# A change to a kernel

A Trainium2 kernel in raw Bass. Each change is traced through the code before it is run; then its result is given, and at the end why.

## The inputs

From the reference program:

~~~python
kernel_name = 'mk_gps_d1_gnn_r32_c95ee0'
~~~

The reference program's inputs, by name, type and shape:

~~~text
x: float32 [625, 256]
src: int32 [20000]
dst: int32 [20000]
L0_gnn_Wq: float32 [256, 256]
L0_gnn_bq: float32 [256]
L0_gnn_Wk: float32 [256, 256]
L0_gnn_bk: float32 [256]
L0_gnn_Wv: float32 [256, 256]
L0_gnn_bv: float32 [256]
L0_gnn_Wskip: float32 [256, 256]
L0_gnn_bskip: float32 [256]
L0_gnn_gamma: float32 [256]
L0_gnn_beta_ln: float32 [256]
L0_mix_w_qkv: float32 [1536, 256]
L0_mix_w_out: float32 [256, 512]
L0_mix_b_out: float32 [256]
L0_ffn_ln1_w: float32 [256]
L0_ffn_ln2_w: float32 [256]
L0_ffn_wq: float32 [256, 256]
L0_ffn_wk: float32 [128, 256]
L0_ffn_wv: float32 [128, 256]
L0_ffn_wo: float32 [256, 256]
L0_ffn_router_w: float32 [8, 256]
L0_ffn_w1: float32 [8, 682, 256]
L0_ffn_w2: float32 [8, 256, 682]
L0_ffn_w3: float32 [8, 682, 256]
~~~

## The kernel

This version passes the check below. Parts that the changes do not touch are left out, as marked.

~~~python
import numpy as np
import concourse.bass as bass
from concourse import mybir
from contextlib import ExitStack
fp32 = mybir.dt.float32
bf16 = mybir.dt.bfloat16
fp16 = mybir.dt.float16
i32 = mybir.dt.int32
u32 = mybir.dt.uint32
ALU = mybir.AluOpType
ACT = mybir.ActivationFunctionType
AX = mybir.AxisListType
N, D = 625, 256
NT, TP = 5, 125
KC = D // 128
# ... lines 16 to 19 left out
NG = ET // EG
# ... lines 21 to 23 left out
NE, HID = 8, 682
HH = HID // 2
HC = 3
# ... lines 27 to 40 stand in the diff
            return ctx.enter_context(nc.sbuf_tensor(name, shape, dt))
        def sem(name):
            return ctx.enter_context(nc.semaphore(name))
# ... lines 44 to 52 left out
        NLATE = 5
        late_flat = W13[:, NE - NLATE:NE, :, :].rearrange("p e k n -> p (e k n)")
# ... lines 55 to 57 left out
        X = late_flat[0:TP, 6624:7904].rearrange("p (i n) -> p i n", i=NT)
        cnt = late_flat[0:TP, 7904:11029].rearrange("p (i n) -> p i n", i=NT)
        edgesg = late_flat[0:NG, 7904:7904 + EG * TP].bitcast(i32)
# ... lines 61 to 68 stand in the diff
        rope = CM[0:TP, 1250:1890].rearrange("p (k i c) -> p k i c", k=2, i=NT)
        yat = CM[0:TP, 1890:2402].rearrange("p (u n) -> p u n", u=2)
# ... lines 71 to 82 stand in the diff
        QKV_MEM = sb("QKV_MEM", [128, 3140])
# ... lines 84 to 91 stand in the diff
        srcf = ER[0:TP, 160:320]
        dstrel = ER[0:TP, 320:1120].rearrange("p (b t) -> p b t", b=NT)
        dsti = ER[0:TP, 1120:1280].bitcast(i32)
        srci = ER[0:TP, 1280:1440].bitcast(i32)
        iota16 = ER[0:TP, 1440:1756].bitcast(fp16)[:, 0:N]
        xnT = sb("xnT", [128, KC, N])
# ... lines 98 to 103 stand in the diff
        bqk = sb("bqk", [128, 4])
        ln2r = sb("ln2r", [TP, D])
        ln2 = ln2r[:, :]
        cf = sb("cf", [128, 128 + 160])
# ... lines 108 to 113 stand in the diff
        identb = cbf[0:TP, 256:256 + TP]
        causal = cbf[0:TP, 384:384 + TP]
        powm = sb("powm", [TP, 80])
        st = sb("st", [TP, NT, 6])
        mv = sb("mv", [TP, NT, 2])
        v_eps = sb("v_eps", [TP, 2 * NT])
        rstd = sb("rstd", [TP, 2 * NT])
# ... lines 121 to 125 left out
        crow = sb("crow", [1, 512])
        rr = sb("rr", [1, 920])
        rangei = sb("rangei", [1, 2, NT], i32)
        mn = sb("mn", [TP, 20])
        den = sb("den", [TP, 20])
        rd = sb("rd", [TP, 4])
        mn2 = sb("mn2", [TP, 20])
# ... lines 133 to 145 stand in the diff
            sem(n) for n in ("var1", "rstd1", "xn_done", "xnT_ps", "xnT_done"))
        bq_scaled, qk_ps, qk_done, vs_ps, vs_copied, vs_done = (
            sem(n) for n in ("bq_scaled", "qk_ps", "qk_done", "vs_ps", "vs_copied", "vs_done"))
        gmm_done, gmm_ps, range_done = sem("gmm_done"), sem("gmm_ps"), sem("range_done")
# ... lines 150 to 160 left out
        h_done, hT_ps, hT_done, qkv_ps, qkr_done, vc_done, qkT_ps, qkT_done, qkr_used = (
            sem(n) for n in ("h_done", "hT_ps", "hT_done", "qkv_ps", "qkr_done", "vc_done", "qkT_ps",
                             "qkT_done", "qkr_used"))
        qkv_used = sem("qkv_used")
        S2_ps, max2_done, exp2_done, ET_ps, ET_done, AV2_done, y_done, O2_used = (
            sem(n) for n in ("S2_ps", "max2_done", "exp2_done", "ET_ps", "ET_done", "AV2_done",
                             "y_done", "O2_used"))
# ... lines 168 to 184 stand in the diff
            sp.dma_start(X, x.rearrange("(i p) c -> p i c", p=TP)).then_inc(ld_x, 16)
            sp.dma_start(cf[:, :], c_f32).then_inc(ld_const, 16)
            sp.dma_start(edgesg, edge_groups).then_inc(ld_edges, 16)
            sp.dma_start(crow[:, :], c_row).then_inc(ld_edges, 16)
# ... lines 189 to 200 left out
            sp.dma_start(rope, c_rope).then_inc(ld_const, 16)
            sp.dma_start(wqkv, w_ffn_qkv).then_inc(ld_ffn, 16)
            sp.dma_start(wo[:, :, :], w_ffn_o).then_inc(ld_ffn, 16)
            sp.dma_start(wr[:, :, :], w_router).then_inc(ld_ffn, 16)
# ... lines 205 to 215 stand in the diff
            sp.wait_ge(M2_done, 1)
            for e in range(NE):
                for j in range(2):
                    sp.dma_start(W2[:, e, HC * j:HC * j + 2, :],
                                 w2[e, HH * j:HH * j + 256, :].rearrange("(k p) d -> p k d", p=128)
# ... lines 221 to 242 stand in the diff
            def link(ins):
                steps[0] += 1
                ins.then_inc(link_pool, 1)
# ... lines 246 to 254 stand in the diff
            nc.gpsimd.tensor_scalar(bqk[:, 0:2], bqk[:, 0:2], -1.0 / 8.0, 0.0, ALU.mult, ALU.add).then_inc(bq_scaled, 1)
            pool.wait_ge(wmean_done, 1)
            wk3 = wkv.rearrange("p k (h c) -> p (k h) c", c=C)
            nc.gpsimd.tensor_tensor(wk3, wk3, wmean[:, :].unsqueeze(2).to_broadcast([128, 32, C]),
                                    ALU.subtract).then_inc(wkv_centred, 1)
# ... lines 260 to 278 left out
            for i in range(NT):
                kk = kvc[0:TP, i, 0:512].rearrange("p (h c) -> p h c", c=C)
                nc.gpsimd.tensor_tensor(kk, kk, rkv[:, i, :].unsqueeze(2).to_broadcast([TP, MH, C]),
                                        ALU.mult).then_inc(kv_normed, 1)
            mask(NT - 1)
            pool.wait_ge(varg, 1)
# ... lines 285 to 315 stand in the diff
                act.wait_ge(xnT_ps, i + 1)
                nc.scalar.copy(xnT[:, :, i * TP:(i + 1) * TP],
                               ps[:, i % 2, 0:256].rearrange("p (k n) -> p k n", k=KC)[:, :, 0:TP]).then_inc(xnT_done, 1)
            act.wait_ge(bq_scaled, 1)
            for j in range(8):
                m, (a, b) = j // 2, HALVES[j % 2]
                act.wait_ge(qk_ps, j + 1)
                nc.scalar.activation(gqkT[:, m, a:b], ps[:, 2 + j % 4, 0:b - a], ACT.Identity,
                                     bias=bqk[:, m:m + 1], scale=-0.125 if m < 2 else 1.0).then_inc(qk_done, 1)
# ... lines 325 to 393 left out
            def ffn_ET(n):
# ... lines 395 to 398 left out
                nc.scalar.copy(AT[:, n % 2, 0:i + 1, :],
                               flat(4)[0:TP, 0:640].rearrange("p (j n) -> p j n", j=NT)[:, 0:i + 1, 0:TP]).then_inc(ET_done, 1)
            def ffn_yT(i):
# ... lines 402 to 407 stand in the diff
                if n >= 3:
                    act.wait_ge(ET_ps, n - 2)
                w = TP * (i + 1)
                nc.scalar.activation(E[:, n % 3, 0:w], flat(2 * (n % 2))[0:TP, 0:w], ACT.Exp,
                                     bias=mn2[:, n:n + 1], scale=1.0,
# ... lines 413 to 430 stand in the diff
            def silu(s, j):
# ... lines 432 to 434 left out
                nc.scalar.activation(sl[:, j, :], ps[:, 2 * j, 0:HH], ACT.Silu).then_inc(silu_done, 1)
            def hT_copy(s, j):
# ... lines 437 to 443 stand in the diff
            silu(0, 1)
            with act.Fori(0, iters) as m:
# ... lines 446 to 454 left out
        def _(pe):
            def two_transposes(bank, rows, src_parts=TP):
                for k in range(KC):
                    ins = nc.tensor.transpose(ps[:, bank, 128 * k:128 * k + src_parts],
                                              rows[:, 128 * k:128 * (k + 1)], ident[0:src_parts, 0:src_parts])
                return ins
# ... lines 461 to 486 left out
            def zeros(start):
                nc.tensor.matmul(big, zero16[:, 0:128], zero16, start=start, stop=not start)
                return nc.tensor.matmul(small, zero16[:, 0:128], zero16[:, 0:N - 512], start=start, stop=not start)
# ... lines 490 to 507 left out
            def mix_kv(i):
                if i >= 2:
                    pe.wait_ge(sq_done, i - 1)
                for j in range(2):
                    for k in range(KC):
                        ins = nc.tensor.matmul(ps[0:TP, 2 + 2 * (i % 2) + j, :], xnT[:, k, i * TP:(i + 1) * TP],
# ... lines 514 to 520 stand in the diff
                    pe.wait_ge(vs_copied, i - 1)
                for k in range(KC):
# ... lines 523 to 647 left out
            def ffn_T(n):
# ... lines 649 to 654 stand in the diff
                ins.then_inc(ET_ps, 1)
# ... lines 656 to 664 left out
            def ffn_yT(i):
                pe.wait_ge(y_done, i + 1)
                if i:
                    pe.wait_ge(x2_done, i)
                two_transposes(7, yat[:, i % 2, :]).then_inc(yT_ps, 1)
            def ffn_wo(i):
                pe.wait_ge(yT_done, i + 1)
                if i:
                    pe.wait_ge(x2_done, i)
                for k in range(KC):
# ... lines 675 to 680 stand in the diff
                    pe.wait_ge(exp2_done, n - 1)
# ... lines 682 to 700 left out
                if n >= 2:
# ... lines 702 to 740 stand in the diff
                for g in range(2):
                    for k in range(KC):
# ... lines 743 to 767 left out
            pe.wait_ge(x2_done, NT)
            pe.wait_ge(ld_w, 16 * (NE - NLATE))
# ... lines 770 to 783 stand in the diff
                    e = expert(s)
# ... lines 785 to 791 stand in the diff
                    down(s - 1, e_last)
            gT(2 * iters, 0)
            down(2 * iters, expert(2 * iters))
        @block.vector
        def _(dve):
            steps = [0]
            def link(ins):
                steps[0] += 1
                ins.then_inc(link_dve, 1)
                dve.wait_ge(link_dve, steps[0])
# ... lines 802 to 855 left out
            for b in range(NT):
                first = dve.value_load(rangei[0:1, 0, b:b + 1], min_val=0, max_val=NG - 1)
                last = dve.value_load(rangei[0:1, 1, b:b + 1], min_val=1, max_val=NG)
                with dve.Fori(first, last) as gi:
                    done = dve.snap(seq, min_val=0, max_val=NT * ET)
                    r = ring[:, bass.ds(dve.snap(slot, min_val=0, max_val=SLOTS - 1), 1), :, :].rearrange("p a k n -> p (a k) n")
                    for k in range(EG):
# ... lines 863 to 865 left out
                        nc.vector.tensor_scalar(r[:, k, 640:768], iota16[:, 0:128],
                                                dstrel[:, b, bass.ds(EG * gi + k, 1)], None,
                                                ALU.is_equal).then_inc(oh_built, 1)
# ... lines 869 to 871 left out
# ... lines 872 to 878 stand in the diff
                                                  1.0 / N, None, ALU.mult)
# ... lines 880 to 884 left out
            def gnn_weigh(n):
                dve.wait_ge(exp_done, n + 1)
                nc.vector.tensor_tensor_reduce(out=E[:, n % 3, :], in0=E[:, n % 3, :], in1=cnt[:, n // 4, :], scale=1.0,
                                               scalar=0.0, op0=ALU.mult, op1=ALU.add,
                                               accum_out=den[:, n:n + 1]).then_inc(A_done, 1)
# ... lines 890 to 958 left out
            def ffn_y(i):
# ... lines 960 to 962 left out
                nc.vector.tensor_tensor(yat[:, i % 2, :].rearrange("p (h c) -> p h c", c=C),
                                        ps[0:TP, 6, 0:256].rearrange("p (h c) -> p h c", c=C),
                                        rd[:, :].unsqueeze(2).to_broadcast([TP, H, C]), ALU.mult).then_inc(y_done, 1)
                dve.wait_ge(y_done, i + 1)
                dve.sem_inc(O2_used, 1)
# ... lines 968 to 1080 stand in the diff
        return w.T.reshape(k // 128, 128, n).transpose(1, 0, 2)
# ... lines 1082 to 1090 left out
    ident = np.eye(128, dtype=np.float32)
    c_f32 = np.zeros((128, 288), np.float32)
# ... lines 1093 to 1099 stand in the diff
    c_bf[:, 0:128] = r[:, None] < r[None, :]
# ... lines 1101 to 1106 left out
    c_rope = np.stack([np.concatenate([cos, cos], 1), np.concatenate([-sin, sin], 1)])
    c_row = np.zeros((1, 512), np.float32)
# ... lines 1109 to 1115 left out
    return dict(
# ... lines 1117 to 1133 left out
        c_f32=c_f32,
        c_bf16=c_bf.astype(bf),
# ... lines 1136 to 1141 stand in the diff
    from concourse.bass_utils import run_bass_kernel_spmd as _run
# ... lines 1143 to 1149 left out
~~~

## The check

Each version is built for the chip and then run in the instruction-level simulator with its race detector on. The run must end, and the outputs must be finite and agree with the reference within bounds. A version can fail by a data race, a semaphore race, a deadlock, NaN or inf, wrong values, a read of memory that it has not written, or a refusal by the build. The simulator fills memory that was never written with NaN and refuses most reads of bytes that still belong to an earlier tile.

## Change 1, to the kernel above

~~~diff
--- before.py
+++ after.py
@@ -27,14 +27,17 @@
 HCW = (128, 128, HH - 256)
 MAXB = 17
 NB = MAXB + 1
+CAP = 640
+RW = D + 2
+XROWS = NE * CAP + 128
 EPS = 1e-5
 EPS_RMS = 1e-6
 BIG = 1e30
 def build(nc, x, edge_groups, edge_src, edge_dst, w_gnn, b_gnn_qk, b_gnn_vs, w_mix_kv, w_mix_q,
           w_mix_out, rows, w_ffn_qkv, w_ffn_o, ln1_col, w_router, w13, w2, c_f32, c_bf16, c_iota,
-          c_rope, c_row, out):
-    xg = nc.dram_tensor("xg_scratch", (NB * 128, D), fp32, kind="Internal").ap()
-    yg = nc.dram_tensor("yg_scratch", (MAXB * 128, D), fp32, kind="Internal").ap()
+          c_rope, c_row, c_pad, out):
+    xg = nc.dram_tensor("xg_scratch", (XROWS, RW), fp32, kind="Internal").ap()
+    acc = nc.dram_tensor("acc_scratch", (N + 128, D), fp32, kind="Internal").ap()
     ctx = ExitStack()
     with ctx:
         def sb(name, shape, dt=fp32):
@@ -61,8 +64,8 @@
         dbd = late_flat[:, 11029:11541].rearrange("p (e n) -> p e n", e=4)
         bvs = late_flat[0:TP, 11541:12053]
         M2 = late_flat[:, 12053:12565].rearrange("p (k n) -> p k n", k=KC)
-        zrow = late_flat[:, 12565:12821]
-        rowv = late_flat[0:TP, 12821:13589].rearrange("p (k n) -> p k n", k=3)
+        pad = late_flat[:, 12565:12565 + RW]
+        rowv = late_flat[0:TP, 12823:13591].rearrange("p (k n) -> p k n", k=3)
         gamma, beta, bout = (rowv[:, k, :] for k in range(3))
         CM = sb("CM", [128, 4352])
         AT = CM[0:TP, 0:1250].rearrange("p (u j n) -> p u j n", u=2, j=NT)
@@ -71,12 +74,11 @@
         yT = CM[:, 2402:2902].rearrange("p (u k n) -> p u k n", u=2, k=KC)
         wqkv = CM[:, 2902:3926].rearrange("p (k n) -> p k n", k=KC)
         zero16 = CM[:, 3926:4182].bitcast(fp16)
-        xblk = CM[:, 0:512].rearrange("p (u n) -> p u n", u=2)
-        xTb = CM[:, 512:1024].rearrange("p (u k n) -> p u k n", u=2, k=KC)
-        gb = CM[:, 1024:1024 + 4 * HH].rearrange("p (u j n) -> p u j n", u=2, j=2)
-        hTb = CM[:, 2390:2390 + 768].rearrange("p (j k n) -> p j k n", j=2, k=HC)
-        yb = CM[:, 3158:3158 + 512].rearrange("p (u n) -> p u n", u=2)
-        sl = CM[:, 3670:3670 + 2 * HH].rearrange("p (j n) -> p j n", j=2)
+        xblk = CM[:, 0:2 * RW].rearrange("p (u n) -> p u n", u=2)
+        xTb = CM[:, 516:1028].rearrange("p (u k n) -> p u k n", u=2, k=KC)
+        gb = CM[:, 1028:1028 + 4 * HH].rearrange("p (u j n) -> p u j n", u=2, j=2)
+        hTb = CM[:, 2392:2392 + 768].rearrange("p (j k n) -> p j k n", j=2, k=HC)
+        sl = CM[:, 3160:3160 + 2 * HH].rearrange("p (j n) -> p j n", j=2)
         NEARLY = 3
         ring = W13[:, 0:NEARLY, :, :].rearrange("p e k n -> p (e k n)")[0:TP, 0:SLOTS * EG * 384].bitcast(fp16)
         ring = ring.rearrange("p (s k n) -> p s k n", s=SLOTS, k=EG)
@@ -84,8 +86,7 @@
         QKT = QKV_MEM[:, 0:1875].rearrange("p (m n) -> p m n", m=3)
         Vc = QKV_MEM[0:TP, 1875:1875 + 640].rearrange("p (i n) -> p i n", i=NT)
         qkr = QKV_MEM[0:TP, 2515:2515 + 384]
-        Y1 = QKV_MEM[0:TP, 0:1280].rearrange("p (i n) -> p i n", i=NT)
-        Y2 = QKV_MEM[0:TP, 1280:2560].rearrange("p (i n) -> p i n", i=NT)
+        yb = QKV_MEM[:, 0:512].rearrange("p (u n) -> p u n", u=2)
         ER = sb("ER", [128, 1888])
         E = ER[0:TP, 0:1875].rearrange("p (s n) -> p s n", s=3)
         dstf = ER[0:TP, 0:160]
@@ -98,6 +99,7 @@
         xn = sb("xn", [TP, NT, D])
         x1 = sb("x1", [TP, NT, D])
         hrow = sb("hrow", [TP, NT, D])
+        rowbuf = hrow[:, :, :].rearrange("p i n -> p (i n)")[:, 0:4 * RW].rearrange("p (u k n) -> p u k n", u=2, k=2)
         wo = sb("wo", [128, KC, D])
         wr = sb("wr", [128, KC, NE])
         ln1c = sb("ln1c", [128, KC])
@@ -108,6 +110,8 @@
         ident = cf[:, 0:128]
         iota8 = cf[0:TP, 128:136]
         thr = cf[0:TP, 136:141]
+        ids = cf[0:TP, 141:146]
+        region = cf[0:TP, 146:154]
         cbf = sb("cbf", [128, 4 * 128], bf16)
         tri = cbf[0:TP, 0:TP]
         ones = cbf[0:TP, 128:128 + TP]
@@ -133,13 +137,16 @@
         den2 = sb("den2", [TP, 20])
         rt = sb("rt", [TP, 864])
         rti = sb("rti", [TP, 64], u32)
-        blki = sb("blki", [1, 32], i32)
+        blki = sb("blki", [1, 2 * NB + 4], i32)
+        slot_w = sb("slot_w", [128, 2])
+        slot_id = sb("slot_id", [128, 2], i32)
         ps = ctx.enter_context(nc.psum_tensor("ps", [128, 8, 512], fp32))
         def flat(b, n=1024):
             return ps[:, b:b + (n + 511) // 512, :].rearrange("p b n -> p (b n)")[:, 0:n]
         ld_x, ld_const, ld_edges, ld_gnn, ld_mix, ld_ffn, ld_rows = (
             sem(n) for n in ("ld_x", "ld_const", "ld_edges", "ld_gnn", "ld_mix", "ld_ffn", "ld_rows"))
-        ld_w, ld_late, xg_zeroed = sem("ld_w"), sem("ld_late"), sem("xg_zeroed")
+        ld_w, ld_late, xg_emptied = sem("ld_w"), sem("ld_late"), sem("xg_emptied")
+        ld_pad, acc_emptied, acc_stored = sem("ld_pad"), sem("acc_emptied"), sem("acc_stored")
         link_dve, link_pool = sem("link_dve"), sem("link_pool")
         consts_set = sem("consts_set")
         var1, rstd1, xn_done, xnT_ps, xnT_done = (
@@ -168,17 +175,23 @@
         yT_ps, yT_done, wo_ps, x2_done = (sem(n) for n in ("yT_ps", "yT_done", "wo_ps", "x2_done"))
         ms3, r3, flat_done, flatT_ps, flatT_done, logit_ps = (
             sem(n) for n in ("ms3", "r3", "flat_done", "flatT_ps", "flatT_done", "logit_ps"))
-        rmax_done, rexp_done, sel_done, rank_ps, blk_done, slot_done, scattered = (
-            sem(n) for n in ("rmax_done", "rexp_done", "sel_done", "rank_ps", "blk_done", "slot_done",
-                             "scattered"))
+        rmax_done, rexp_done, sel_done, rank_ps, rank_used, blk_done, slot_done, scattered = (
+            sem(n) for n in ("rmax_done", "rexp_done", "sel_done", "rank_ps", "rank_used", "blk_done",
+                             "slot_done", "scattered"))
         xblk_ld = [sem("xblk_ld0"), sem("xblk_ld1")]
-        y_stored, last_y_stored, y_free = sem("y_stored"), sem("last_y_stored"), sem("y_free")
+        y_added, last_y_added, y_free = sem("y_added"), sem("last_y_added"), sem("y_free")
         mxT_ps, mxT_done, ab_ps, silu_done, g_done, gT_ps, gT_copied, y_ps, y_copied = (
             sem(n) for n in ("mxT_ps", "mxT_done", "ab_ps", "silu_done", "g_done", "gT_ps",
                              "gT_copied", "y_ps", "y_copied"))
-        y_gathered, out_done, out_stored = sem("y_gathered"), sem("out_done"), sem("out_stored")
+        res_done, meta_done, out_stored = sem("res_done"), sem("meta_done"), sem("out_stored")
         block = ctx.enter_context(nc.Block())
         MIX_OUT = (9, 11, 13, 15, 17)
+        FT_BANK = (5, 5, 7, 0, 2)
+        LG_BANK = (5, 5, 1, 1, 3)
+        def R(i, a, n):
+            return rt[:, 64 * (i + 1) + a:64 * (i + 1) + a + n]
+        def sel_of(i):
+            return rt[:, 840 + 4 * i:844 + 4 * i].bitcast(bf16)
         HALVES = ((0, 313), (313, 625))
         @block.sync
         def _(sp):
@@ -205,11 +218,11 @@
             sp.dma_start(ln1c[:, :], ln1_col).then_inc(ld_ffn, 16)
             for e in range(NEARLY, NE - NLATE):
                 sp.dma_start(W13[:, e, :, :], w13[:, e, :, :]).then_inc(ld_w, 16)
-            sp.wait_ge(consts_set, 3)
-            sp.dma_start(xg.rearrange("(p j) c -> p j c", p=128),
-                         zrow.unsqueeze(1).to_broadcast([128, NB, D])).then_inc(xg_zeroed, 16)
-            sp.dma_start(yg.rearrange("(p j) c -> p j c", p=128),
-                         zrow.unsqueeze(1).to_broadcast([128, MAXB, D])).then_inc(xg_zeroed, 16)
+            sp.dma_start(pad, c_pad).then_inc(ld_pad, 16)
+            sp.wait_ge(ld_pad, 16)
+            sp.dma_start(xg.rearrange("(j p) c -> p j c", p=128),
+                         pad.unsqueeze(1).to_broadcast([128, XROWS // 128, RW])).then_inc(xg_emptied, 16)
+            sp.dma_start(acc[N:N + 128, :], pad[:, 0:D]).then_inc(acc_emptied, 16)
             sp.wait_ge(cnt_ps, NT)
             for e in range(NEARLY):
                 sp.dma_start(W13[:, e, :, :], w13[:, e, :, :]).then_inc(ld_w, 16)
@@ -221,22 +234,31 @@
                                  ).then_inc(ld_late, 16)
                     sp.dma_start(W2[0:HCW[2], e, HC * j + 2, :],
                                  w2[e, HH * j + 256:HH * (j + 1), :]).then_inc(ld_late, 16)
+            sp.wait_ge(xg_emptied, 16)
+            sp.wait_ge(acc_emptied, 16)
             sp.wait_ge(var2, 1)
             for e in range(NE - NLATE, NE):
                 sp.dma_start(W13[:, e, :, :], w13[:, e, :, :]).then_inc(ld_late, 16)
+            for i in range(NT):
+                sp.wait_ge(res_done, i + 1)
+                sp.dma_start(acc[i * TP:(i + 1) * TP, :], x1[:, i, :]).then_inc(acc_stored, 16)
+            def rows_of(s):
+                return sp.value_load(blki[0:1, bass.ds(s + NB, 1)], min_val=0, max_val=NE * CAP)
+            sp.wait_ge(blk_done, 1)
+            iters = sp.value_load(blki[0:1, 2 * NB:2 * NB + 1], min_val=1, max_val=(MAXB - 1) // 2)
+            first, second = rows_of(0), rows_of(1)
             sp.wait_ge(scattered, 16 * 2 * NT)
-            sp.wait_ge(blk_done, 1)
-            iters = sp.value_load(blki[0:1, NB:NB + 1], min_val=1, max_val=(MAXB - 1) // 2)
-            sp.dma_start(xblk[:, 0, :], xg[0:128, :]).then_inc(xblk_ld[0], 16)
-            sp.dma_start(xblk[:, 1, :], xg[128:256, :]).then_inc(xblk_ld[1], 16)
+            sp.dma_start(xblk[:, 0, :], xg[bass.ds(first, 128), :]).then_inc(xblk_ld[0], 16)
+            sp.dma_start(xblk[:, 1, :], xg[bass.ds(second, 128), :]).then_inc(xblk_ld[1], 16)
             with sp.Fori(0, iters) as m:
                 for u, s in ((0, 2 * m + 1), (1, 2 * m + 2)):
+                    row = rows_of(s + 1)
                     sp.wait_ge(mxT_ps, s)
-                    sp.dma_start(xblk[:, u, :], xg[bass.ds(s * 128 + 128, 128), :]).then_inc(xblk_ld[u], 16)
-            for i in range(NT):
-                sp.wait_ge(out_done, i + 1)
-                sp.dma_start(out.rearrange("(i p) c -> p i c", p=TP)[:, i, :], x1[:, i, :]).then_inc(out_stored, 16)
-            sp.wait_ge(out_stored, 16 * NT)
+                    sp.wait_ge(meta_done, s)
+                    sp.dma_start(xblk[:, u, :], xg[bass.ds(row, 128), :]).then_inc(xblk_ld[u], 16)
+            sp.wait_ge(last_y_added, 16)
+            sp.dma_start(out, acc[0:N, :]).then_inc(out_stored, 16)
+            sp.wait_ge(out_stored, 16)
         @block.gpsimd
         def _(pool):
             steps = [0]
@@ -246,9 +268,8 @@
                 pool.wait_ge(link_pool, steps[0])
             nc.gpsimd.memset(powm[:, :], -0.5).then_inc(consts_set, 1)
             nc.gpsimd.memset(zero16, 0.0).then_inc(consts_set, 1)
-            nc.gpsimd.memset(zrow, 0.0).then_inc(consts_set, 1)
             nc.gpsimd.memset(dbd, 0.0).then_inc(consts_set, 1)
-            pool.wait_ge(consts_set, 4)
+            pool.wait_ge(consts_set, 3)
             pool.wait_ge(var1, 1)
             nc.gpsimd.tensor_tensor(rstd[:, 0:NT], v_eps[:, 0:NT], powm[:, 0:NT], ALU.pow).then_inc(rstd1, 1)
             pool.wait_ge(ld_gnn, 48)
@@ -285,31 +306,38 @@
             nc.gpsimd.tensor_tensor(rstd[:, 0:NT], v_eps[:, 0:NT], powm[:, 0:NT], ALU.pow).then_inc(rstdg, 1)
             pool.wait_ge(var2, 1)
             nc.gpsimd.tensor_tensor(rstd[:, :], v_eps[:, :], powm[:, 0:2 * NT], ALU.pow).then_inc(r2, 1)
-            pool.wait_ge(ms3, 1)
-            nc.gpsimd.tensor_tensor(rstd[:, 0:NT], v_eps[:, 0:NT], powm[:, 0:NT], ALU.pow).then_inc(r3, 1)
-            pool.wait_ge(slot_done, 1)
-            pool.wait_ge(xg_zeroed, 32)
-            for k in range(2):
-                for i in range(NT):
+            def scatter(i):
+                pool.wait_ge(slot_done, i + 1)
+                pool.wait_ge(xg_emptied, 16)
+                for k in range(2):
                     nc.gpsimd.indirect_dma_start(
-                        xg, bass.IndirectOffsetOnAxis(rti[:, 40 + 5 * k + i:41 + 5 * k + i], 0),
-                        hrow[:, i, :], None).then_inc(scattered, 16)
+                        xg, bass.IndirectOffsetOnAxis(rti[:, 40 + 2 * i + k:41 + 2 * i + k], 0),
+                        rowbuf[:, i % 2, k, :], None).then_inc(scattered, 16)
+            for i in range(NT):
+                pool.wait_ge(ms3, i + 1)
+                nc.gpsimd.tensor_tensor(rstd[:, i:i + 1], v_eps[:, i:i + 1], powm[:, i:i + 1], ALU.pow).then_inc(r3, 1)
+                if i:
+                    scatter(i - 1)
+                if i < NT - 1:
+                    nc.gpsimd.tensor_tensor(x1[:, i, :], x1[:, i, :], xn[:, i, :], ALU.add).then_inc(res_done, 1)
+            scatter(NT - 1)
+            nc.gpsimd.tensor_tensor(x1[:, NT - 1, :], x1[:, NT - 1, :], xn[:, NT - 1, :], ALU.add).then_inc(res_done, 1)
             pool.wait_ge(blk_done, 1)
-            iters = pool.value_load(blki[0:1, NB:NB + 1], min_val=1, max_val=(MAXB - 1) // 2)
+            iters = pool.value_load(blki[0:1, 2 * NB:2 * NB + 1], min_val=1, max_val=(MAXB - 1) // 2)
+            def add_rows(u):
+                pool.wait_ge(acc_stored, 16 * NT)
+                pool.wait_ge(acc_emptied, 16)
+                return nc.gpsimd.indirect_dma_start(
+                    acc, bass.IndirectOffsetOnAxis(slot_id[:, u:u + 1], 0), yb[:, u, :], None,
+                    compute_op=ALU.add)
             with pool.Fori(0, iters) as m:
                 for u, s in ((0, 2 * m), (1, 2 * m + 1)):
                     pool.wait_ge(y_copied, s + 2)
-                    pool.dma_start(yg[bass.ds(s * 128, 128), :], yb[:, u, :]).then_inc(y_stored, 16)
-                    pool.wait_ge(y_stored, 16 * s + 16)
+                    add_rows(u).then_inc(y_added, 16)
+                    pool.wait_ge(y_added, 16 * s + 16)
                     pool.sem_inc(y_free, 1)
             pool.wait_ge(y_copied, 2 * iters + 2)
-            pool.dma_start(yg[bass.ds(iters * 256, 128), :], yb[:, 0, :]).then_inc(last_y_stored, 16)
-            pool.wait_ge(last_y_stored, 16)
-            for i in range(NT):
-                for k, Y in ((0, Y1), (1, Y2)):
-                    nc.gpsimd.indirect_dma_start(
-                        Y[:, i, :], None, yg,
-                        bass.IndirectOffsetOnAxis(rti[:, 40 + 5 * k + i:41 + 5 * k + i], 0)).then_inc(y_gathered, 16)
+            add_rows(0).then_inc(last_y_added, 16)
         @block.scalar
         def _(act):
             for i in range(NT):
@@ -402,6 +430,14 @@
                 act.wait_ge(yT_ps, i + 1)
                 nc.scalar.copy(yT[:, i % 2, :, :],
                                ps[:, 7, 0:256].rearrange("p (k n) -> p k n", k=KC)[:, :, 0:TP]).then_inc(yT_done, 1)
+            def flatT_copy(i):
+                act.wait_ge(flatT_ps, i + 1)
+                nc.scalar.copy(xnT[:, :, i * TP:(i + 1) * TP],
+                               ps[:, FT_BANK[i], 0:256].rearrange("p (k n) -> p k n", k=KC)[:, :, 0:TP]).then_inc(flatT_done, 1)
+            def router_exp(i):
+                act.wait_ge(rmax_done, i + 1)
+                nc.scalar.activation(R(i, 16, 8), R(i, 8, 8), ACT.Exp, bias=R(i, 52, 1),
+                                     accum_out=R(i, 53, 1)).then_inc(rexp_done, 1)
             for n in range(20):
                 i = n // 4
                 act.wait_ge(max2_done, n + 1)
@@ -413,18 +449,20 @@
                                      accum_out=den2[:, n:n + 1]).then_inc(exp2_done, 1)
                 if n >= 2:
                     ffn_ET(n - 2)
-                if n % 4 == 3 and 7 <= n < 19:
+                if n % 4 == 3 and n >= 7:
                     ffn_yT(i - 1)
+                if n % 4 == 2 and n >= 10:
+                    flatT_copy(i - 2)
+                if n % 4 == 0 and n >= 12:
+                    router_exp(i - 3)
             ffn_ET(18)
-            ffn_yT(3)
             ffn_ET(19)
-            ffn_yT(NT - 1)
-            for i in range(NT):
-                act.wait_ge(flatT_ps, i + 1)
-                nc.scalar.copy(xnT[:, :, i * TP:(i + 1) * TP],
-                               ps[:, i % 2, 0:256].rearrange("p (k n) -> p k n", k=KC)[:, :, 0:TP]).then_inc(flatT_done, 1)
-            act.wait_ge(rmax_done, 1)
-            nc.scalar.activation(rt[:, 64:104], rt[:, 64:104], ACT.Exp).then_inc(rexp_done, 1)
+            router_exp(2)
+            flatT_copy(3)
+            ffn_yT(4)
+            router_exp(3)
+            flatT_copy(4)
+            router_exp(4)
             def xT_copy(s, u):
                 act.wait_ge(mxT_ps, s + 1)
                 nc.scalar.copy(xTb[:, u, :, :], ps[:, 7, 0:256].rearrange("p (k n) -> p k n", k=KC)).then_inc(mxT_done, 1)
@@ -437,7 +475,7 @@
                 act.wait_ge(gT_ps, 2 * s + j + 1)
                 nc.scalar.copy(hTb[:, j, :, :], ps[:, 4 + j, 0:384].rearrange("p (k n) -> p k n", k=HC)).then_inc(gT_copied, 1)
             act.wait_ge(blk_done, 1)
-            iters = act.value_load(blki[0:1, NB:NB + 1], min_val=1, max_val=(MAXB - 1) // 2)
+            iters = act.value_load(blki[0:1, 2 * NB:2 * NB + 1], min_val=1, max_val=(MAXB - 1) // 2)
             xT_copy(0, 0)
             silu(0, 0)
             xT_copy(1, 1)
@@ -514,7 +552,7 @@
                                                wkv[:, k, 512 * j:512 * (j + 1)], start=(k == 0), stop=(k == KC - 1))
                 ins.then_inc(kv_ps, 1)
             pe.wait_ge(range_done, 1)
-            pe.wait_ge(consts_set, 4)
+            pe.wait_ge(consts_set, 3)
             count(0)
             for i in range(NT):
                 if i >= 2:
@@ -649,6 +687,8 @@
                 pe.wait_ge(exp2_done, n + 1)
                 if n >= 1:
                     pe.wait_ge(ET_done, n)
+                if n == 16:
+                    pe.wait_ge(rank_used, 2)
                 for j in range(n // 4 + 1):
                     ins = nc.tensor.transpose(flat(4)[0:TP, 128 * j:128 * j + TP], E[:, n % 3, TP * j:TP * (j + 1)],
                                               ident[0:TP, 0:TP])
@@ -675,6 +715,27 @@
                     ins = nc.tensor.matmul(ps[0:TP, 7, 256:512], yT[:, i % 2, k, :], wo[:, k, :],
                                            start=(k == 0), stop=(k == KC - 1))
                 ins.then_inc(wo_ps, 1)
+            def flatT(i):
+                pe.wait_ge(flat_done, i + 1)
+                two_transposes(FT_BANK[i], rowbuf[:, i % 2, 0, :]).then_inc(flatT_ps, 1)
+            def logits(i):
+                pe.wait_ge(flatT_done, i + 1)
+                if i:
+                    pe.wait_ge(rank_used, i)
+                for k in range(KC):
+                    ins = nc.tensor.matmul(ps[0:TP, LG_BANK[i], 256:256 + NE], xnT[:, k, i * TP:(i + 1) * TP],
+                                           wr[:, k, :], start=(k == 0), stop=(k == KC - 1))
+                ins.then_inc(logit_ps, 1)
+            def rank(i):
+                pe.wait_ge(sel_done, i + 1)
+                for j in range(i + 1):
+                    ins = nc.tensor.matmul(ps[0:TP, LG_BANK[i], 272:272 + NE], tri if j == i else ones, sel_of(j),
+                                           start=(j == 0), stop=(j == i))
+                if i == NT - 1:
+                    for j in range(NT):
+                        ins = nc.tensor.matmul(ps[0:TP, LG_BANK[i], 288:288 + NE], ones, sel_of(j), start=(j == 0),
+                                               stop=(j == NT - 1))
+                ins.then_inc(rank_ps, 1)
             for n in range(20):
                 i, h = n // 4, n % 4
                 if n >= 2:
@@ -702,39 +763,32 @@
                     ffn_T(n - 2)
                 if n >= 3:
                     ffn_AV(n - 3)
+                if n >= 12 and h == 0:
+                    rank(i - 3)
+                if n >= 11 and h == 3:
+                    logits(i - 2)
+                if n >= 10 and h == 2:
+                    flatT(i - 2)
+                if n >= 7 and h == 3:
+                    ffn_yT(i - 1)
                 if n >= 8 and h == 0:
-                    ffn_yT(i - 2)
-                if n >= 8 and h == 2:
                     ffn_wo(i - 2)
             ffn_T(18)
             ffn_AV(17)
+            logits(2)
+            ffn_wo(3)
             ffn_T(19)
-            ffn_yT(3)
             ffn_AV(18)
+            rank(2)
             ffn_AV(19)
-            ffn_wo(3)
+            flatT(3)
             ffn_yT(4)
+            logits(3)
             ffn_wo(4)
-            for i in range(NT):
-                pe.wait_ge(flat_done, i + 1)
-                if i >= 2:
-                    pe.wait_ge(flatT_done, i - 1)
-                two_transposes(i % 2, hrow[:, i, :]).then_inc(flatT_ps, 1)
-            for i in range(NT):
-                pe.wait_ge(flatT_done, i + 1)
-                for k in range(KC):
-                    ins = nc.tensor.matmul(ps[0:TP, 2, NE * i:NE * (i + 1)], xnT[:, k, i * TP:(i + 1) * TP], wr[:, k, :],
-                                           start=(k == 0), stop=(k == KC - 1))
-            ins.then_inc(logit_ps, 1)
-            pe.wait_ge(sel_done, 1)
-            sel = rt[:, 840:860].bitcast(bf16).rearrange("p (i e) -> p i e", i=NT)
-            for i in range(NT):
-                for j in range(i + 1):
-                    nc.tensor.matmul(ps[0:TP, 3, NE * i:NE * (i + 1)], tri if j == i else ones, sel[:, j, :],
-                                     start=(j == 0), stop=(j == i))
-            for j in range(NT):
-                ins = nc.tensor.matmul(ps[0:TP, 3, 64:64 + NE], ones, sel[:, j, :], start=(j == 0), stop=(j == NT - 1))
-            ins.then_inc(rank_ps, 1)
+            rank(3)
+            flatT(4)
+            logits(4)
+            rank(4)
             def up_gate(s, u, j, e):
                 if not isinstance(s, int):
                     pe.wait_ge(g_done, 2 * s + j - 1)
@@ -770,14 +824,14 @@
             pe.wait_ge(ld_late, 16 * (4 * NE + NLATE))
             nc.tensor.matmul(ps[:, 4, :], zero16[:, 0:128], zero16, start=True, stop=True)
             nc.tensor.matmul(ps[:, 5, :], zero16[:, 0:128], zero16, start=True, stop=True)
-            iters = pe.value_load(blki[0:1, NB:NB + 1], min_val=1, max_val=(MAXB - 1) // 2)
+            iters = pe.value_load(blki[0:1, 2 * NB:2 * NB + 1], min_val=1, max_val=(MAXB - 1) // 2)
             pe.wait_ge(xblk_ld[0], 16)
-            two_transposes(7, xblk[:, 0, :], 128).then_inc(mxT_ps, 1)
+            two_transposes(7, xblk[:, 0, 0:D], 128).then_inc(mxT_ps, 1)
             e0 = expert(0)
             pe.wait_ge(mxT_done, 1)
             up_gate(0, 0, 0, e0)
             pe.wait_ge(xblk_ld[1], 16)
-            two_transposes(7, xblk[:, 1, :], 128).then_inc(mxT_ps, 1)
+            two_transposes(7, xblk[:, 1, 0:D], 128).then_inc(mxT_ps, 1)
             up_gate(0, 0, 1, e0)
             with pe.Fori(0, iters) as m:
                 for u, s in ((1, 2 * m + 1), (0, 2 * m + 2)):
@@ -785,7 +839,7 @@
                     pe.wait_ge(mxT_done, s + 1)
                     up_gate(s, u, 0, e)
                     pe.wait_ge(xblk_ld[1 - u], 16 * m + 32)
-                    two_transposes(7, xblk[:, 1 - u, :], 128).then_inc(mxT_ps, 1)
+                    two_transposes(7, xblk[:, 1 - u, 0:D], 128).then_inc(mxT_ps, 1)
                     gT(s - 1, 1 - u)
                     up_gate(s, u, 1, e)
                     e_last = expert(s - 1)
@@ -872,7 +926,7 @@
             dve.wait_ge(cnt_done, 2 * NT)
             def mix_dbd():
                 dve.wait_ge(dots_ps, 1)
-                dve.wait_ge(consts_set, 4)
+                dve.wait_ge(consts_set, 3)
                 for r in (0, 64):
                     ins = nc.vector.tensor_scalar(dbd[r:r + 64, :, r:r + 64],
                                                   ps[r:r + 64, 7, :].rearrange("p (e n) -> p e n", e=4)[:, :, r:r + 64],
@@ -968,113 +1022,122 @@
             def ffn_x2(i):
                 dve.wait_ge(wo_ps, i + 1)
                 nc.vector.tensor_tensor(xn[:, i, :], ps[0:TP, 7, 256:512], xn[:, i, :], ALU.add).then_inc(x2_done, 1)
+                dve.wait_ge(x2_done, i + 1)
+                link(nc.vector.tensor_tensor_reduce(out=rt[:, 400:656], in0=xn[:, i, :], in1=xn[:, i, :], scale=1.0 / D,
+                                                    scalar=0.0, op0=ALU.mult, op1=ALU.add, accum_out=rt[:, 30 + i:31 + i]))
+                nc.vector.tensor_scalar(v_eps[:, i:i + 1], rt[:, 30 + i:31 + i], EPS_RMS, None, ALU.add).then_inc(ms3, 1)
+            def flat_rows(i):
+                if i >= 2:
+                    dve.wait_ge(scattered, 32 * (i - 1))
+                dve.wait_ge(r3, i + 1)
+                for k in range(2):
+                    ins = nc.vector.scalar_tensor_tensor(out=rowbuf[:, i % 2, k, 0:D], in0=xn[:, i, :],
+                                                         scalar=rstd[:, i:i + 1], in1=ln2, op0=ALU.mult, op1=ALU.mult)
+                    if k == 0:
+                        ins.then_inc(flat_done, 1)
+                nc.vector.tensor_copy(rowbuf[:, i % 2, :, D + 1:D + 2],
+                                      ids[:, i:i + 1].unsqueeze(1).to_broadcast([TP, 2, 1]))
+            def top2(i):
+                dve.wait_ge(logit_ps, i + 1)
+                link(nc.vector.tensor_copy(R(i, 0, 8), ps[0:TP, LG_BANK[i], 256:256 + NE]))
+                link(nc.vector.max(out=R(i, 8, 8), in_=R(i, 0, 8)))
+                nc.vector.tensor_scalar(R(i, 52, 1), R(i, 8, 1), -1.0, None, ALU.mult).then_inc(rmax_done, 1)
+                link(nc.vector.max_index(out=rti[:, 8 * i:8 * i + 8], in_max=R(i, 8, 8), in_values=R(i, 0, 8)))
+                link(nc.vector.tensor_copy(R(i, 24, 2), rti[:, 8 * i:8 * i + 2]))
+                oh = R(i, 32, 16).rearrange("p (k e) -> p k e", k=2)
+                link(nc.vector.tensor_tensor(oh, iota8.unsqueeze(1).to_broadcast([TP, 2, NE]),
+                                             R(i, 24, 2).unsqueeze(2).to_broadcast([TP, 2, NE]), ALU.is_equal))
+                nc.vector.tensor_tensor(sel_of(i), oh[:, 0, :], oh[:, 1, :], ALU.add).then_inc(sel_done, 1)
+            def slots(i):
+                dve.wait_ge(rexp_done, i + 1)
+                link(nc.vector.tensor_scalar(R(i, 26, 1), R(i, 53, 1), 1e-9, 1.0, ALU.mult, ALU.add))
+                link(nc.vector.tensor_tensor(R(i, 26, 1), R(i, 26, 1), R(i, 17, 1), ALU.add))
+                link(nc.vector.reciprocal(R(i, 27, 1), R(i, 26, 1)))
+                nc.vector.tensor_copy(rowbuf[:, i % 2, 0, D:D + 1], R(i, 27, 1))
+                nc.vector.tensor_tensor(rowbuf[:, i % 2, 1, D:D + 1], R(i, 27, 1), R(i, 17, 1), ALU.mult)
+                dve.wait_ge(rank_ps, i + 1)
+                oh = R(i, 32, 16).rearrange("p (k e) -> p k e", k=2)
+                nc.vector.tensor_tensor(R(i, 54, 8), ps[0:TP, LG_BANK[i], 272:272 + NE], region, ALU.add).then_inc(rank_used, 1)
+                dve.wait_ge(rank_used, i + 1)
+                link(nc.vector.tensor_tensor(oh, oh, R(i, 54, 8).unsqueeze(1).to_broadcast([TP, 2, NE]), ALU.mult))
+                link(nc.vector.tensor_reduce(R(i, 28, 2), oh, AX.X, ALU.add))
+                nc.vector.tensor_copy(rti[:, 40 + 2 * i:42 + 2 * i], R(i, 28, 2)).then_inc(slot_done, 1)
             for n in range(20):
                 i = n // 4
                 dve.wait_ge(S2_ps, n + 1)
                 nc.vector.tensor_reduce(mn2[:, n:n + 1], flat(2 * (n % 2))[0:TP, 0:TP * (i + 1)], AX.X, ALU.max,
                                         negate=True).then_inc(max2_done, 1)
-                if n % 4 == 3 and n > 4:
+                if n % 4 == 2 and n >= 6:
                     ffn_y(i - 1)
-                if n % 4 == 3 and n >= 11:
+                if n % 4 == 0 and n >= 8:
                     ffn_x2(i - 2)
+                if n % 4 == 1 and n >= 9:
+                    flat_rows(i - 2)
+                if n % 4 == 3 and n >= 11 and n < 19:
+                    top2(i - 2)
+                if n % 4 == 0 and n >= 12:
+                    slots(i - 3)
+            top2(2)
+            ffn_x2(3)
+            slots(2)
+            flat_rows(3)
             ffn_y(4)
-            ffn_x2(3)
+            top2(3)
             ffn_x2(4)
-            dve.wait_ge(x2_done, NT)
-            for i in range(NT):
-                ins = nc.vector.tensor_tensor_reduce(out=hrow[:, i, :], in0=xn[:, i, :], in1=xn[:, i, :], scale=1.0 / D,
-                                                     scalar=0.0, op0=ALU.mult, op1=ALU.add, accum_out=rt[:, 30 + i:31 + i])
-            link(ins)
-            nc.vector.tensor_scalar(v_eps[:, 0:NT], rt[:, 30:35], EPS_RMS, None, ALU.add).then_inc(ms3, 1)
-            dve.wait_ge(r3, 1)
-            for i in range(NT):
-                nc.vector.scalar_tensor_tensor(out=hrow[:, i, :], in0=xn[:, i, :], scalar=rstd[:, i:i + 1], in1=ln2,
-                                               op0=ALU.mult, op1=ALU.mult).then_inc(flat_done, 1)
-            dve.wait_ge(logit_ps, 1)
-            dve.wait_ge(qkT_ps, NT)
-            def t3(a, n=NE):
-                return rt[:, a:a + NT * n].rearrange("p (i e) -> p i e", i=NT)
-            def bc(a):
-                return rt[:, a:a + NT].unsqueeze(2).to_broadcast([TP, NT, NE])
-            lg = ps[0:TP, 2, 0:40].rearrange("p (i e) -> p i e", i=NT)
-            link(nc.vector.tensor_reduce(rt[:, 35:40], lg, AX.X, ALU.max))
-            nc.vector.tensor_tensor(t3(64), lg, bc(35), ALU.subtract).then_inc(rmax_done, 1)
-            dve.wait_ge(rexp_done, 1)
-            link(nc.vector.tensor_reduce(rt[:, 40:45], t3(64), AX.X, ALU.add))
-            link(nc.vector.reciprocal(rt[:, 40:45], rt[:, 40:45]))
-            link(nc.vector.tensor_tensor(t3(64), t3(64), bc(40), ALU.mult))
-            for i in range(NT):
-                ins = nc.vector.max(out=rt[:, 104 + 8 * i:112 + 8 * i], in_=rt[:, 64 + 8 * i:72 + 8 * i])
-            link(ins)
-            for i in range(NT):
-                ins = nc.vector.max_index(out=rti[:, 8 * i:8 * i + 8], in_max=rt[:, 104 + 8 * i:112 + 8 * i],
-                                          in_values=rt[:, 64 + 8 * i:72 + 8 * i])
-            link(ins)
-            link(nc.vector.tensor_copy(rt[:, 144:184], rti[:, 0:40]))
-            top, idx = t3(104), t3(144)
-            io = iota8.unsqueeze(1).to_broadcast([TP, NT, NE])
-            nc.vector.tensor_tensor(t3(184), io, idx[:, :, 0:1].to_broadcast([TP, NT, NE]), ALU.is_equal)
-            link(nc.vector.tensor_tensor(t3(224), io, idx[:, :, 1:2].to_broadcast([TP, NT, NE]), ALU.is_equal))
-            nc.vector.tensor_tensor(rt[:, 840:860].bitcast(bf16).rearrange("p (i e) -> p i e", i=NT), t3(184), t3(224),
-                                    ALU.add).then_inc(sel_done, 1)
-            link(nc.vector.tensor_tensor(rt[:, 45:50], top[:, :, 0], top[:, :, 1], ALU.add))
-            link(nc.vector.tensor_scalar(rt[:, 45:50], rt[:, 45:50], 1e-9, None, ALU.add))
-            link(nc.vector.reciprocal(rt[:, 45:50], rt[:, 45:50]))
-            nc.vector.tensor_tensor(rt[:, 50:55], top[:, :, 0], rt[:, 45:50], ALU.mult)
-            nc.vector.tensor_tensor(rt[:, 55:60], top[:, :, 1], rt[:, 45:50], ALU.mult)
-            dve.wait_ge(rank_ps, 1)
-            tot = ps[0:TP, 3, 64:72]
-            link(nc.vector.tensor_tensor(rt[:, 264:304].rearrange("p (e k) -> p e k", e=NE),
-                                         tot.unsqueeze(2).to_broadcast([TP, NE, 5]),
-                                         thr.unsqueeze(1).to_broadcast([TP, NE, 5]), ALU.is_gt))
-            link(nc.vector.tensor_reduce(rt[:, 304:312], rt[:, 264:304].rearrange("p (e k) -> p e k", e=NE), AX.X, ALU.add))
-            link(nc.vector.tensor_tensor_scan(rt[:, 312:320], cf[0:TP, 160:168], rt[:, 304:312], 0.0,
-                                              ALU.mult, ALU.add))
-            link(nc.vector.tensor_tensor(rt[:, 320:328], rt[:, 312:320], rt[:, 304:312], ALU.subtract))
-            link(nc.vector.tensor_scalar(rt[:, 320:328], rt[:, 320:328], 128.0, None, ALU.mult))
-            link(nc.vector.tensor_tensor(t3(328), ps[0:TP, 3, 0:40].rearrange("p (i e) -> p i e", i=NT),
-                                         rt[:, 320:328].unsqueeze(1).to_broadcast([TP, NT, NE]), ALU.add))
-            nc.vector.tensor_tensor(t3(184), t3(184), t3(328), ALU.mult)
-            link(nc.vector.tensor_tensor(t3(224), t3(224), t3(328), ALU.mult))
-            nc.vector.tensor_reduce(rt[:, 370:375], t3(184), AX.X, ALU.add)
-            link(nc.vector.tensor_reduce(rt[:, 375:380], t3(224), AX.X, ALU.add))
-            nc.vector.tensor_copy(rti[:, 40:50], rt[:, 370:380]).then_inc(slot_done, 1)
+            slots(3)
+            flat_rows(4)
+            top2(4)
+            slots(4)
+            tot = ps[0:1, LG_BANK[NT - 1], 288:288 + NE]
+            blks, upto = rr[:, 700:708], rr[:, 708:716]
+            link(nc.vector.tensor_tensor(rr[:, 640:680].rearrange("p (e k) -> p e k", e=NE),
+                                         tot.unsqueeze(2).to_broadcast([1, NE, 5]),
+                                         thr[0:1, :].unsqueeze(1).to_broadcast([1, NE, 5]), ALU.is_gt))
+            link(nc.vector.tensor_reduce(blks, rr[:, 640:680].rearrange("p (e k) -> p e k", e=NE), AX.X, ALU.add))
+            link(nc.vector.tensor_tensor_scan(upto, cf[0:1, 160:168], blks, 0.0, ALU.mult, ALU.add))
             e_of = rr[:, 720:720 + NB * NE].rearrange("p (g e) -> p g e", g=NB)
-            link(nc.vector.tensor_tensor(e_of, rt[0:1, 312:320].unsqueeze(1).to_broadcast([1, NB, NE]),
+            e_blk = rr[:, 0:NB * NE].rearrange("p (g e) -> p g e", g=NB)
+            link(nc.vector.tensor_tensor(e_of, upto.unsqueeze(1).to_broadcast([1, NB, NE]),
                                          crow[:, 480:480 + NB].unsqueeze(2).to_broadcast([1, NB, NE]), ALU.is_le))
-            link(nc.vector.tensor_reduce(rr[:, 880:880 + NB], e_of, AX.X, ALU.add))
-            link(nc.vector.tensor_scalar(rr[:, 880:880 + NB], rr[:, 880:880 + NB], float(NE - 1), None, ALU.min))
-            link(nc.vector.tensor_tensor(rr[:, 910:918], rt[0:1, 319:320].to_broadcast([1, 8]), crow[:, 500:508], ALU.is_gt))
-            link(nc.vector.tensor_reduce(rr[:, 880 + NB:881 + NB], rr[:, 910:918], AX.X, ALU.add))
-            nc.vector.tensor_copy(blki[:, 0:NB + 1], rr[:, 880:881 + NB]).then_inc(blk_done, 1)
+            nc.vector.tensor_tensor(rr[:, 600:608], upto[:, 7:8].to_broadcast([1, 8]), crow[:, 500:508], ALU.is_gt)
+            link(nc.vector.tensor_tensor(e_blk, e_of, blks.unsqueeze(1).to_broadcast([1, NB, NE]), ALU.mult))
+            nc.vector.tensor_reduce(rr[:, 200:200 + NB], e_of, AX.X, ALU.add)
+            nc.vector.tensor_reduce(rr[:, 236:237], rr[:, 600:608], AX.X, ALU.add)
+            link(nc.vector.tensor_reduce(rr[:, 240:240 + NB], e_blk, AX.X, ALU.add))
+            link(nc.vector.tensor_tensor(rr[:, 240:240 + NB], crow[:, 480:480 + NB], rr[:, 240:240 + NB], ALU.subtract))
+            link(nc.vector.tensor_scalar(rr[:, 240:240 + NB], rr[:, 240:240 + NB], 128.0, None, ALU.mult))
+            link(nc.vector.scalar_tensor_tensor(out=rr[:, 218:218 + NB], in0=rr[:, 200:200 + NB], scalar=float(CAP),
+                                                in1=rr[:, 240:240 + NB], op0=ALU.mult, op1=ALU.add))
+            nc.vector.tensor_scalar(rr[:, 200:200 + NB], rr[:, 200:200 + NB], float(NE - 1), None, ALU.min)
+            link(nc.vector.tensor_scalar(rr[:, 218:218 + NB], rr[:, 218:218 + NB], float(NE * CAP), None, ALU.min))
+            nc.vector.tensor_copy(blki[:, 0:2 * NB + 1], rr[:, 200:201 + 2 * NB]).then_inc(blk_done, 1)
             dve.wait_ge(blk_done, 1)
             def gate(s, u, j):
                 dve.wait_ge(silu_done, 2 * s + j + 1)
                 nc.vector.tensor_tensor(gb[:, u, j, :], ps[:, 2 * j + 1, 0:HH], sl[:, j, :], ALU.mult).then_inc(g_done, 1)
-            iters = dve.value_load(blki[0:1, NB:NB + 1], min_val=1, max_val=(MAXB - 1) // 2)
+            iters = dve.value_load(blki[0:1, 2 * NB:2 * NB + 1], min_val=1, max_val=(MAXB - 1) // 2)
             dve.sem_inc(y_copied, 1)
             dve.sem_inc(y_free, 2)
             def y_copy(s, u):
                 dve.wait_ge(y_ps, s + 1)
                 dve.wait_ge(y_free, s + 1)
-                nc.vector.tensor_copy(yb[:, u, :], ps[:, 6, 0:D]).then_inc(y_copied, 1)
+                nc.vector.tensor_scalar(yb[:, u, :], ps[:, 6, 0:D], slot_w[:, u:u + 1], None,
+                                        ALU.mult).then_inc(y_copied, 1)
+            def meta(u, s):
+                dve.wait_ge(y_free, s + 1)
+                dve.wait_ge(xblk_ld[u], s // 2 * 16 + 16 if isinstance(s, int) else 16 * m + 16 + 16 * (1 - u))
+                nc.vector.tensor_copy(slot_w[:, u:u + 1], xblk[:, u, D:D + 1])
+                nc.vector.tensor_copy(slot_id[:, u:u + 1], xblk[:, u, D + 1:D + 2]).then_inc(meta_done, 1)
             gate(0, 0, 0)
             gate(0, 0, 1)
+            meta(0, 0)
             with dve.Fori(0, iters) as m:
                 for u, s in ((1, 2 * m + 1), (0, 2 * m + 2)):
                     gate(s, u, 0)
                     gate(s, u, 1)
+                    meta(u, s)
                     y_copy(s - 1, 1 - u)
             y_copy(2 * iters, 0)
-            for i in range(NT):
-                ins = nc.vector.tensor_tensor(x1[:, i, :], x1[:, i, :], xn[:, i, :], ALU.add)
-            link(ins)
-            for i in range(NT):
-                dve.wait_ge(y_gathered, 16 * 2 * NT)
-                link(nc.vector.scalar_tensor_tensor(out=x1[:, i, :], in0=Y1[:, i, :], scalar=rt[:, 50 + i:51 + i],
-                                                    in1=x1[:, i, :], op0=ALU.mult, op1=ALU.add))
-                nc.vector.scalar_tensor_tensor(out=x1[:, i, :], in0=Y2[:, i, :], scalar=rt[:, 55 + i:56 + i],
-                                               in1=x1[:, i, :], op0=ALU.mult, op1=ALU.add).then_inc(out_done, 1)
 def laid_out(a):
     def cols(w):
         n, k = w.shape
@@ -1093,7 +1156,11 @@
     c_f32[:, 0:128] = ident
     c_f32[:, 128:136] = np.arange(8)
     c_f32[:, 136:141] = np.arange(5) * 128
+    c_f32[:, 141:146] = np.arange(128)[:, None] + TP * np.arange(NT)
+    c_f32[:, 146:154] = CAP * np.arange(NE)
     c_f32[:, 160:168] = 1.0
+    c_pad = np.zeros((128, RW), np.float32)
+    c_pad[:, D + 1] = N + np.arange(128)
     bf = mybir.dt.np(bf16)
     r = np.arange(128)
     c_bf = np.zeros((128, 512), np.float32)
@@ -1136,6 +1203,7 @@
         c_iota=np.arange(N).astype(np.float16),
         c_rope=c_rope.reshape(2, NT, TP, C).transpose(2, 0, 1, 3).astype(np.float32),
         c_row=c_row,
+        c_pad=c_pad,
     )
 def kernel(**inputs):
     import concourse.bacc as _bacc
~~~

### Trace

1. The hunks, in order.
- Constants and DRAM: `CAP`, `RW` = 258, `XROWS` = 5248; `xg` becomes 5248 x 258; `yg` is replaced by `acc` (753 x 256).
- Views: `pad` at `late_flat` 12565, `rowv` shifted by 2; `xblk`, `xTb`, `gb`, `hTb`, `sl` moved in `CM`; `yb` in `QKV_MEM`; `Y1`/`Y2` gone; `rowbuf` over `hrow`; `ids`, `region` in `cf`; `blki` 40 wide; `slot_w`, `slot_id`.
- Semaphores: `xg_emptied`, `ld_pad`, `acc_*`, `rank_used`, `y_added`, `res_done`, `meta_done`; tables `FT_BANK` and `LG_BANK`.
- SP: loads the pad, fills `xg`, stores `x1` into `acc`, loads blocks by row, one final copy to `out`.
- Pool: `consts_set` count 3, per-tile power, scatter, residual add, accumulating scatter.
- ACT, PE, DVE: the router runs per tile inside the 20-step attention loop; DVE builds the block table and `meta`.

2. Space and shapes. `pad` spans 12565..12823 and `rowv` ends at 12823 + 768 = 13591. Five experts of 2 x 1364 give 13640, so it fits. In `CM`, `gb` ends at 1028 + 1364 = 2392, `hTb` at 3160, `sl` at 3160 + 682 = 3842, below `zero16` at 3926. `rowbuf` takes 1032 of 1280 columns. 5248 / 128 = 41 exactly. `blki` needs 37 of 40. These close.

3. Does `consts_set` still reach its waits? Three Pool memsets remain, and the Pool, PE and DVE waits printed all read 3. Closed.

4. Is `pad` overwritten by a late expert load while the DMAs read it? SP has `sp.wait_ge(xg_emptied, 16)` and `sp.wait_ge(acc_emptied, 16)` before `for e in range(NE - NLATE, NE)`. One DMA feeds each, so 16 means it finished. Closed.

5. PE schedule by hand, n = 4i + h.
- `flatT(i - 2)` at n = 10, 14, 18: tiles 0, 1, 2; then 3, 4 after the loop.
- `ffn_yT(i - 1)` at n = 7, 11, 15, 19: tiles 0 to 3; then 4.
- `ffn_wo(i - 2)` at n = 8, 12, 16: tiles 0, 1, 2; then 3, 4.
- `rank(i - 3)` at n = 12, 16: tiles 0, 1; then 2, 3, 4.
- `logits(i - 2)` under `if n >= 11 and h == 3:` at n = 11, 15, 19: tiles 0, 1, 2. After the loop the code calls `logits(2)`, `logits(3)`, `logits(4)`.
So tile 2 is computed twice, and `logit_ps` gets six increments. On DVE the matching line is `if n % 4 == 3 and n >= 11 and n < 19:`, so `top2` runs at n = 11 and 15 and then once each for 2, 3, 4: five waits with targets 1 to 5.

6. Does the first `logits(2)`, at n = 19, itself collide? It writes bank 1, columns 256:264. Attention n = 18 used banks 0 and 1. The call waits `flatT_done` 3, posted by ACT's `flatT_copy(2)` at n = 18, after the exponential of n = 18 on that strict FIFO, and that exponential waited for DVE's maximum. No reader of bank 1 is left. Its `rank_used` 2 wait is met by `slots(1)` at DVE n = 16. The first copy is safe.

7. The second `logits(2)`. DVE leaves its loop and enters `top2(2)`: `dve.wait_ge(logit_ps, i + 1)` asks for 3, which the first copy supplies. DVE then runs `nc.vector.tensor_copy(R(i, 0, 8), ps[0:TP, LG_BANK[i], 256:256 + NE])` on bank 1. Meanwhile PE passes `ffn_T(18)` and `ffn_AV(17)` and issues the second `logits(2)`, writing the same eight columns. What could hold PE? `pe.wait_ge(flatT_done, 3)` and `pe.wait_ge(rank_used, 2)` are already met. `ffn_T(18)` needs `exp2_done` 19 and `ET_done` 18, from ACT. `ffn_AV`'s lines are left out, but `sel_done` 3, the post that follows this read, is awaited only later, in `rank(2)`. Nothing printed orders the DVE read with the second PE write. The Trainium skill's PSUM page says a TensorE write and a VectorE read on one bank and quadrant collide without arbitration and need a semaphore. This is a same-bytes conflict.

8. The surplus increment goes on. After the second copy `logit_ps` is 4. DVE's `top2(3)` waits for 4, which tile 2's repeat meets. `logits(3)` also writes bank 1 and waits only `flatT_done` 4 and `rank_used` 3; `slots(2)` posts the latter before `flat_rows(3)` and `top2(3)` on DVE. So `top2(3)` may read bank 1 before or during `logits(3)`. The same holds one step on: `top2(4)` waits for 5, which `logits(3)` meets, and reads bank 3 before `logits(4)` writes it. Were no race reported, routing of tiles 3 and 4 would use wrong logits.

9. Does anything block earlier? At n = 18 `ffn_T(16)` waits `rank_used` 2; `rank(1)` was issued at n = 16 and `slots(1)` runs at DVE n = 16, so it proceeds. `flatT(2)` into bank 7 waits `flat_done` 3, which follows `ffn_x2(2)`. `ffn_yT(3)` at n = 19 overwrites bank 7 only after `logits(2)` in that same trip has waited `flatT_done` 3. No cycle appears.

10. Banks for tiles 0 and 1. Bank 5 is free of attention until `ffn_T(16)`, since j = 3 ends at column 509 of bank 4. `flatT(1)` waits `flat_done` 2, which DVE posts after its `rank_used` 1 wait in `slots(0)`. Closed.

11. `flat_rows(2)` waits `scattered` 32 while `scatter(1)` may already be in flight: `slots(1)` at n = 16 releases it before n = 17. The DMA page of the Trainium skill warns that increments of two DMAs sharing a semaphore can mix. This is a possible semaphore race; it depends on the order of DMAs on one Pool queue, which that page does not promise.

12. The other new accesses, briefly. `rowbuf` reuses `hrow`, and whether the removed `dve.wait_ge(qkT_ps, NT)` guarded something in left-out lines is undecided. `meta` waits `y_free` s + 1, so at s = 2 it waits for 3, the finished add of s = 0. `add_rows` waits `acc_stored` 80 and `acc_emptied` 16. These close.

13. Weighing. The repeated `logits(2)` is certain from the printed conditions: PE rewrites bank 1 with nothing ordering it against DVE's read in `top2(2)`, and the off-by-one count leaves `top2(3)` and `top2(4)` unordered with their producers. The `scattered` wait comes earlier in time but is only possible. The forecast is a data race on PSUM; without the detector, wrong values.

Verdict before the run: it fails with a data race (chance of passing: 4 in 100).

### Result

The version failed with a semaphore race.

~~~text
SemaphoreRace: DVE (I-4441) waits for semaphore $199 scattered >= 32, which can be met by Pool (I-297) (incremented it to 16), Pool (I-300) (incremented it to 32) and also by Pool (I-308) (incremented it to 48), Pool (I-311) (incremented it to 64): on hardware the wait may pass after either.
~~~

## Trying a fix

Step 11 found this fault: `flat_rows(2)` waits for 32 from `scatter(0)` (I-297, I-300), while `scatter(1)` (I-308, I-311) can already add to `scattered`. One semaphore per `rowbuf` half separates them. Steps 5 to 8 found another count fault, the repeated `logits(2)`, mended too.

~~~diff
--- before.py
+++ after.py
@@ -176,7 +176,8 @@
         ms3, r3, flat_done, flatT_ps, flatT_done, logit_ps = (
             sem(n) for n in ("ms3", "r3", "flat_done", "flatT_ps", "flatT_done", "logit_ps"))
-        rmax_done, rexp_done, sel_done, rank_ps, rank_used, blk_done, slot_done, scattered = (
+        rmax_done, rexp_done, sel_done, rank_ps, rank_used, blk_done, slot_done = (
             sem(n) for n in ("rmax_done", "rexp_done", "sel_done", "rank_ps", "rank_used", "blk_done",
-                             "slot_done", "scattered"))
+                             "slot_done"))
+        scattered = [sem("scattered0"), sem("scattered1")]
         xblk_ld = [sem("xblk_ld0"), sem("xblk_ld1")]
         y_added, last_y_added, y_free = sem("y_added"), sem("last_y_added"), sem("y_free")
@@ -248,5 +249,6 @@
             iters = sp.value_load(blki[0:1, 2 * NB:2 * NB + 1], min_val=1, max_val=(MAXB - 1) // 2)
             first, second = rows_of(0), rows_of(1)
-            sp.wait_ge(scattered, 16 * 2 * NT)
+            sp.wait_ge(scattered[0], 32 * ((NT + 1) // 2))
+            sp.wait_ge(scattered[1], 32 * (NT // 2))
             sp.dma_start(xblk[:, 0, :], xg[bass.ds(first, 128), :]).then_inc(xblk_ld[0], 16)
             sp.dma_start(xblk[:, 1, :], xg[bass.ds(second, 128), :]).then_inc(xblk_ld[1], 16)
@@ -313,5 +315,5 @@
                     nc.gpsimd.indirect_dma_start(
                         xg, bass.IndirectOffsetOnAxis(rti[:, 40 + 2 * i + k:41 + 2 * i + k], 0),
-                        rowbuf[:, i % 2, k, :], None).then_inc(scattered, 16)
+                        rowbuf[:, i % 2, k, :], None).then_inc(scattered[i % 2], 16)
             for i in range(NT):
                 pool.wait_ge(ms3, i + 1)
@@ -776,5 +778,4 @@
             ffn_T(18)
             ffn_AV(17)
-            logits(2)
             ffn_wo(3)
             ffn_T(19)
@@ -1029,5 +1030,5 @@
             def flat_rows(i):
                 if i >= 2:
-                    dve.wait_ge(scattered, 32 * (i - 1))
+                    dve.wait_ge(scattered[i % 2], 32 * (i // 2))
                 dve.wait_ge(r3, i + 1)
                 for k in range(2):
~~~

DVE waits for 32, 32 and 64 on the matching half; the next scatter on that half follows `slot_done`, after the wait. SP waits for totals 96 and 64. Keeping the `logits(2)` at n = 19 preserves its `flatT_done` wait before `ffn_yT(3)` overwrites bank 7, and makes five `logit_ps` posts. One more semaphore is needed. Left-out lines and the untested block loop remain the risk, but no second fault is seen. Chance of passing: 79 in 100.

The patched version passed the check.

The run confirms the two patched places together; neither the split of `scattered` nor the removal of the post-loop `logits(2)` was run alone, and the patched version was not run on a chip. The split cures the fault and keeps `scatter(1)` free to overlap `scatter(0)`; it gives up one more semaphore and no part of the change. The repeated `logits(2)` never showed in a run, so its removal rests on the trace's count.

## Why change 1 failed

The deciding rule is in the message and in the Trainium skill's DMA page: a DMA's 16 is posted by engines that finish independently, so DMAs in flight on one semaphore can fill each other's count. Before the change, `scattered` was waited on only for its full total.

A chip would be harmed too: the wait could pass while tile 0's scatter still reads `rowbuf[:, 0]`, which DVE then overwrites.

The trace in hindsight. Step 11 found the wait and the unordered `scatter(1)`, but called it "a possible semaphore race", and step 13 ranked it below the PSUM race as "only possible". It was assumed that a fault must happen on some particular DMA order to count. The check fails when a wait can be met by increments that it did not count and that are ordered neither after the wait nor after the increments it did count, and `slots(1)` before `flat_rows(2)` shows that from printed code, at n = 17, before `top2(2)` is reached.

The doubled `logits(2)` of steps 5 to 8 agrees with the printed code, but the failing run stopped elsewhere, so no run showed its race. The patched version drops the post-loop call. It keeps the one at n = 19, and with it the `flatT_done` 3 wait on which step 9 relied before `ffn_yT(3)`.

To carry over. When a change adds a mid-stream wait on a semaphore shared by several DMAs, check whether each later DMA on it is ordered after the wait, or after the increments that the wait counts. If it is ordered after neither, rank it as a failure even if the usual order looks safe.
